# A change to a kernel

A Trainium2 kernel in Tile. Each change is traced through the code before it is run; then its result is given, and at the end why.

## The inputs

The reference program's inputs, by name, type and shape:

~~~text
x: float32 [6250, 256]
src: int32 [100000]
dst: int32 [100000]
edge_weight: float32 [100000]
L0_gnn_W0: float32 [256, 256]
L0_gnn_b0: float32 [256]
L0_gnn_g0: float32 [256]
L0_gnn_beta0: float32 [256]
L0_gnn_W1: float32 [256, 256]
L0_gnn_b1: float32 [256]
L0_gnn_g1: float32 [256]
L0_gnn_beta1: float32 [256]
L0_ffn_Wr: float32 [256, 8]
L0_ffn_br: float32 [8]
L0_ffn_ln_g: float32 [8, 256]
L0_ffn_ln_b: float32 [8, 256]
L0_ffn_W1: float32 [8, 256, 1024]
L0_ffn_b1: float32 [8, 1024]
L0_ffn_W2: float32 [8, 1024, 256]
L0_ffn_b2: float32 [8, 256]
L1_gnn_W_self: float32 [256, 256]
L1_gnn_b_self: float32 [256]
L1_gnn_W_msg: float32 [256, 256]
L1_gnn_b_msg: float32 [256]
L1_gnn_ln_gamma: float32 [256]
L1_gnn_ln_beta: float32 [256]
L1_ffn_attention_mask: float32 [8, 1, 1, 512]
L1_ffn_wr: float32 [256, 1]
L1_ffn_br: float32 [1]
L1_ffn_w1: float32 [256, 1024]
L1_ffn_b1: float32 [1024]
L1_ffn_w2: float32 [1024, 256]
L1_ffn_b2: float32 [256]
~~~

## The kernel

This version passes the check below. Parts that the changes do not touch are left out, as marked.

~~~python
from contextlib import ExitStack
import concourse.bass as bass
import concourse.tile as tile
from concourse import mybir
F32 = mybir.dt.float32
F16 = mybir.dt.float16
I32 = mybir.dt.int32
AF = mybir.ActivationFunctionType
OP = mybir.AluOpType
AX = mybir.AxisListType
PSUM = bass.MemoryType.PSUM
N = 6250
D = 256
E = 100000
P = 128
NB = 49
NPAD = NB * P
SB = 256
NI = 25
R = 18
NR = (E + R - 1) // R
JG = 7
NJG = NB // JG
IC = NI * R
SX = 16.0
SW = 64.0
EPS = 1e-5
FAR = 16384
NE = 8
HID = 1024
TB = 256
REG = NPAD + TB
NBLK = 56
ROW = 2 * D + 8
NPERM = NE * REG + TB
WC1 = 2 * 2 * HID + 16
WCOL = WC1 + 8 * 2 * D + D
C2 = (E + P - 1) // P
KK = N // 2 - 1
SMB = 11
LEAD = 7
# ... lines 42 to 47 stand in the diff
def bc_rows(ap, n):
    return bass.AP(tensor=ap.tensor, offset=ap.offset, ap=[[0, n], [1, ap.shape[1]]])
class K:
    def __init__(self, ctx, tc, A):
        self.ctx, self.tc, self.nc, self.A = ctx, tc, tc.nc, A
    def pool(self, name, bufs=1, psum=False):
        if psum:
            return self.tc.tile_pool(name=name, bufs=bufs, space=PSUM)
        return self.tc.tile_pool(name=name, bufs=bufs)
    def consts(self):
        nc = self.nc
        cp = self.cp = self.ctx.enter_context(self.pool("cp"))
        wk = self.ctx.enter_context(self.pool("cwk"))
        def iota(name, shape, pattern, base, cm, dt):
            f = cp.tile(shape, F32, name=name + "f")
            nc.gpsimd.iota(f, pattern=pattern, base=base, channel_multiplier=cm,
                           allow_small_or_imprecise_dtypes=True)
            if dt == F32:
                return f
            h = cp.tile(shape, F16, name=name)
            nc.vector.tensor_copy(h, f)
            return h
        self.pidx = iota("pidx", [P, 1], [[0, 1]], 0, 1, F32)
        jp = iota("jp", [P, P], [[1, P]], 0, -1, F32)
        self.jblk = iota("jblk", [P, NB], [[1, NB]], 0, 0, F32)
        self.iotaB = iota("iotaB", [P, NBLK], [[1, NBLK]], 0, 0, F32)
        self.iotaS = iota("iotaS", [P, SB], [[1, SB]], 0, 0, F16)
        self.identf = cp.tile([P, P], F32, name="identf")
        nc.vector.tensor_scalar(self.identf, jp, 0.0, None, op0=OP.is_equal)
        self.ident = cp.tile([P, P], F16, name="ident")
        nc.vector.tensor_scalar(self.ident, jp, 0.0, None, op0=OP.is_equal)
        self.stri = cp.tile([P, P], F16, name="stri")
        nc.vector.tensor_scalar(self.stri, jp, 0.0, None, op0=OP.is_gt)
        self.ltf = cp.tile([P, P], F32, name="ltf")
        nc.vector.tensor_scalar(self.ltf, jp, 0.0, None, op0=OP.is_lt)
        self.ones = cp.tile([P, P], F16, name="ones")
        nc.vector.memset(self.ones, 1.0)
        self.mhalf = cp.tile([P, 16], F32, name="mhalf")
        nc.vector.memset(self.mhalf, -0.5)
    def rsqrt(self, out, var, n, eps, scale=1.0):
        nc = self.nc
        t = self.wk.tile([P, n], F32, name=f"rs{n}")
        s2 = 1.0 / (scale * scale)
        nc.vector.tensor_scalar(t, var, s2, eps * s2, op0=OP.mult, op1=OP.add)
        nc.gpsimd.tensor_tensor(out, t, self.mhalf[:, :n], op=OP.pow)
    def norm0(self):
        nc, tc = self.nc, self.tc
        self.X0F = tc.dram_tile([NPAD, D], F32, name="X0F")
        self.wk = self.wk0
        G = JG
        for g in range(NB // G):
            xb = self.wk.tile([P, G, D], F32, name="xb", bufs=2)
            nc.sync.dma_start(xb, self.A["x"][g * G * P:(g + 1) * G * P, :].rearrange("(c p) f -> p c f", p=P))
            st = self.wk.tile([P, G, 6], F32, name="st0")
            mv = self.wk.tile([P, G, 2], F32, name="mv0")
            for c in range(G):
                nc.vector.bn_stats(st[:, c, :], xb[:, c, :])
                nc.vector.bn_aggr(mv[:, c, :], st[:, c, :])
            rs = self.wk.tile([P, G], F32, name="rs0")
            self.rsqrt(rs, mv[:, :, 1], G, EPS, SX)
            nm = self.wk.tile([P, G], F32, name="nm0")
            nc.vector.scalar_tensor_tensor(nm, mv[:, :, 0], -1.0, rs, op0=OP.mult, op1=OP.mult)
            xf = self.wk.tile([P, G, D], F32, name="xf", bufs=2)
            for c in range(G):
                nc.scalar.activation(xf[:, c, :], xb[:, c, :], AF.Identity, bias=nm[:, c:c + 1], scale=rs[:, c:c + 1])
            hs = self.x0hl[:, g * G:(g + 1) * G, :]
            nc.vector.tensor_copy(hs[:, :, 0:D], xf)
            nc.vector.tensor_sub(hs[:, :, D:2 * D], xf, hs[:, :, 0:D])
            nc.sync.dma_start(self.X0F[g * G * P:(g + 1) * G * P, :].rearrange("(c p) f -> p c f", p=P), xf)
        nc.vector.memset(self.x0hl[:, :, 2 * D:2 * D + 1], 1.0)
    def windows(self, pool, ps):
        nc, A = self.nc, self.A
        NH = A["heads"].shape[1]
        hi = pool.tile([P, NH], I32, name="hi")
        nc.sync.dma_start(hi, A["heads"])
        hf = pool.tile([P, NH], F32, name="hf")
        nc.vector.tensor_copy(hf, hi)
        edge = pool.tile([P, NB], F32, name="edge")
        nc.vector.tensor_scalar(edge, self.jblk, float(P), None, op0=OP.mult)
        cm = pool.tile([P, NB, NH], F32, name="cm")
        nc.vector.tensor_tensor(cm, bc(hf[:, None, :], [P, NB, NH]), bc(edge[:, :, None], [P, NB, NH]), op=OP.is_lt)
# ... lines 129 to 142 left out
    def bucket_consts(self, pool):
        nc = self.nc
        def iota(name, shape, pattern, base):
            f = pool.tile(shape, F32, name=name + "f", tag="iof")
            nc.gpsimd.iota(f, pattern=pattern, base=base, channel_multiplier=0, allow_small_or_imprecise_dtypes=True)
# ... lines 148 to 152 left out
    def buckets(self, pool, ps, g):
        nc = self.nc
        js = slice(g * JG, (g + 1) * JG)
# ... lines 156 to 160 left out
        sl = pool.tile([P, JG, R], F16, name="sl")
        nc.vector.scalar_tensor_tensor(sl, ti, -256.0, src, op0=OP.mult, op1=OP.add)
# ... lines 163 to 166 left out
        nc.vector.tensor_tensor(v, tj, bc(self.jblk[:, js, None], [P, JG, R]), op=OP.is_equal)
# ... lines 168 to 170 left out
        full = [P, JG, NI, R]
        nc.vector.tensor_tensor(B, bc(sb[:, :, None, :], full), bc(self.iotaI[:, None], full), op=OP.is_equal)
        BS = pool.tile([P, JG, 2 * NI, R], F16, name="BS")
        nc.vector.tensor_tensor(BS[:, :, 0:NI], B, bc(sl[:, :, None, :], full), op=OP.mult)
        nc.vector.tensor_tensor(BS[:, :, NI:2 * NI], B, bc(dl[:, :, None, :], full), op=OP.mult)
        po = ps.tile([P, JG, 2 * NI], F32, name="po")
        for t in range(JG):
# ... lines 178 to 188 left out
            nc.vector.tensor_tensor(oh, bc(rk[:, None, :], [P, P, R]), self.iotaL, op=OP.is_equal)
# ... lines 190 to 205 left out
    def split(self, out_hi, out_lo, src, scale, tmp):
        nc = self.nc
        nc.vector.tensor_scalar(out_hi, src, scale, None, op0=OP.mult)
        nc.vector.scalar_tensor_tensor(out_lo, src, scale, out_hi, op0=OP.mult, op1=OP.subtract)
# ... lines 210 to 240 left out
    def mp_pools(self, ctx, b=False):
# ... lines 242 to 244 left out
        self.px = ctx.enter_context(self.pool("px", 1, True))
        self.wa = ctx.enter_context(self.pool("wa", 3))
        self.wp = ctx.enter_context(self.pool("wp", 2))
    def p4_pools(self, ctx):
        self.pa = ctx.enter_context(self.pool("pa", 2, True))
        self.p4 = ctx.enter_context(self.pool("p4", 1, True))
        self.px = ctx.enter_context(self.pool("px4", 1, True))
        self.pf = ctx.enter_context(self.pool("pf", 2, True))
        self.py = ctx.enter_context(self.pool("py", 1, True))
        self.wr = ctx.enter_context(self.pool("wr", 1))
        self.w4 = ctx.enter_context(self.pool("w4", 1))
    def build(self, i, g):
        nc = self.nc
        js = slice(g * JG, (g + 1) * JG)
        d = self.wa.tile([P, P, JG], F16, name="dm")
        nc.vector.tensor_tensor(d, bc(self.slD[:, i, None, js], [P, P, JG]), self.iotaD, op=OP.is_equal)
        at = self.wa.tile([P, JG, SB], F16, name="at")
        for t in range(JG):
            if t % 2 == 0:
                p = self.pt.tile([P, 2, SB], F32, name="pa")
            s = self.wa.tile([P, SB], F16, name="sm", bufs=SMB)
            nc.vector.tensor_scalar(s, self.iotaS, self.slS[:, i, g * JG + t:g * JG + t + 1], None, op0=OP.is_equal)
            nc.tensor.matmul(p[:, t % 2, :], d[:, :, t], s, start=True, stop=True)
            if t % 2 or t == JG - 1:
                nc.scalar.copy(at[:, t - t % 2:t + 1, :], p[:, 0:t % 2 + 1, :])
            if t == JG - 1:
                nc.sync.dma_start(self.AT[i, :, js, :], at)
            yield at
    def apply(self, i, j, at, xhl, extra, acc):
        nc = self.nc
        for h in range(2):
            w = at[:, j % JG, h * P:(h + 1) * P]
# ... lines 277 to 287 left out
    def tr(self, uh):
        nc = self.nc
        pT = self.px.tile([P, 2, 2, P], F16, name="pT")
# ... lines 291 to 298 left out
    def linear(self, uT, W, brow):
        nc = self.nc
        ph = self.px.tile([P, D], F32, name="ph")
        nc.tensor.matmul(ph, self.ones, brow, start=True, stop=False)
        for k in range(2):
            for a, b in ((0, 0), (0, 1), (1, 0)):
                nc.tensor.matmul(ph, uT[:, a, k, :], W[:, k, b, :], start=False, stop=(k == 1 and a == 1))
        return ph
    def stats(self, ph, eps):
# ... lines 308 to 310 left out
        nc.vector.bn_stats(st, ph)
# ... lines 312 to 315 left out
    def spread(self, todo, n, gen, slots):
        for k in slots:
            todo.setdefault(n + k, []).append(gen)
    def run_todo(self, todo, n=None):
        for m in (sorted(todo) if n is None else [n]):
            for f in todo.pop(m, []):
                next(f, None)
    SLOTS_A = (-12, 9, 11, 13, 15, 17, 26, 28, 30, 32, 35)
    SLOTS_B = (-12, 1, 2, 6, 7, 11, 13, 14, 16, 17, 20, 21, 23, 24, 27, 30, 31, 33, 36, 38, 40, 43, 45)
    def layer_a(self):
        ats = {}
        def builds():
            for i in range(NI):
                for g in range(NJG):
                    for at in self.build(i, g):
                        ats[i, g] = at
                        yield
        b = builds()
        for _ in range(LEAD):
            next(b, None)
        prep = self.prep_experts()
        todo = {}
        for n in range(NI * NB):
            i, j = divmod(n, NB)
            if j == 0:
                acc = [self.pu.tile([P, D + 2], F32, name=f"acc{h}") for h in range(2)]
                for h in range(2):
                    if 2 * i + h < NB:
                        self.spread(todo, n + NB + 15 * h, self.post_a(2 * i + h, acc[h]), self.SLOTS_A)
            next(b, None)
            self.apply(i, j, ats[i, j // JG], self.x0hl, 1, acc)
            self.run_todo(todo, n)
            if n > 2 * NB and n % 8 == 0:
                next(prep, None)
        self.run_todo(todo)
        for _ in prep:
            pass
    def layer_b(self):
        nc = self.nc
        ats = {}
        def load(m):
            if m < NI * NJG:
                i, g = divmod(m, NJG)
                at = self.wa.tile([P, JG, SB], F16, name="at2", bufs=5)
                nc.sync.dma_start(at, self.AT[i, :, g * JG:(g + 1) * JG, :])
                ats[i, g] = at
        for m in range(4):
            load(m)
        todo = {}
        for n in range(NI * NB):
            i, j = divmod(n, NB)
            if j == 0:
                acc = [self.pu.tile([P, D + 2], F32, name=f"acc{h}") for h in range(2)]
                for h in range(2):
                    if 2 * i + h < NB:
                        self.spread(todo, n + NB + 24 * h, self.post_b(2 * i + h, acc[h]), self.SLOTS_B)
# ... lines 372 to 374 left out
            self.run_todo(todo, n)
        self.run_todo(todo)
    def post_a(self, blk, acc):
# ... lines 378 to 394 left out
        ph = self.linear(uT, self.W0, self.b0)
        yield
        t, mv = self.stats(ph, EPS * (SX * SW) ** 2)
        yield
        rs = wp.tile([P, 1], F32, name="rs")
        nc.gpsimd.tensor_tensor(rs, t, self.mhalf[:, :1], op=OP.pow)
        yield
        hn = wp.tile([P, D], F32, name="hn")
        nc.vector.tensor_scalar(hn, ph, mv[:, 0:1], rs, op0=OP.subtract, op1=OP.mult)
        yield
        nc.gpsimd.tensor_mul(hn, hn, self.g0)
        nc.gpsimd.tensor_add(hn, hn, self.be0)
        yield
        hh = wp.tile([P, D], F32, name="h")
        nc.scalar.activation(hh, hn, AF.Silu)
        nc.scalar.activation(self.x1hl[:, blk, 0:D], hh, AF.Copy, scale=SX)
        hs = wp.tile([P, D], F32, name="hs")
        nc.scalar.activation(hs, hh, AF.Copy, scale=SX)
        nc.gpsimd.tensor_sub(self.x1hl[:, blk, D:2 * D], hs, self.x1hl[:, blk, 0:D])
        nc.sync.dma_start(self.H1F[blk * P:(blk + 1) * P, :], hs)
    def post_b(self, blk, acc):
        nc, wp = self.nc, self.wp
        rows = slice(blk * P, (blk + 1) * P)
# ... lines 418 to 431 left out
        ph = self.linear(uT, self.W1, self.b1)
        yield
        t, mv = self.stats(ph, EPS * (SX * SW) ** 2)
        yield
        rs = wp.tile([P, 1], F32, name="rs")
        nc.gpsimd.tensor_tensor(rs, t, self.mhalf[:, :1], op=OP.pow)
        yield
        hn = wp.tile([P, D], F32, name="hn")
        nc.vector.tensor_scalar(hn, ph, mv[:, 0:1], rs, op0=OP.subtract, op1=OP.mult)
        yield
        nc.gpsimd.tensor_mul(hn, hn, self.g1)
        nc.gpsimd.tensor_add(hn, hn, self.be1)
        yield
        hh = wp.tile([P, D], F32, name="h")
        nc.scalar.activation(hh, hn, AF.Silu)
# ... lines 447 to 453 left out
        rs = wp.tile([P, 1], F32, name="rs")
        nc.gpsimd.tensor_tensor(rs, t, self.mhalf[:, :1], op=OP.pow)
        yield
        nm = wp.tile([P, 1], F32, name="nm")
        nc.vector.scalar_tensor_tensor(nm, mv[:, 0:1], -1.0, rs, op0=OP.mult, op1=OP.mult)
        xt = wp.tile([P, D], F32, name="xt")
        nc.scalar.activation(xt, x1, AF.Identity, bias=nm, scale=rs)
        yield
        t, mv = self.stats(xt, EPS)
        rs = wp.tile([P, 1], F32, name="rs")
        nc.gpsimd.tensor_tensor(rs, t, self.mhalf[:, :1], op=OP.pow)
        yield
        pX = self.px.tile([P, 2, P], F32, name="pX")
# ... lines 467 to 472 left out
        nc.vector.tensor_scalar(rs2, rs, SX, None, op0=OP.mult)
# ... lines 474 to 478 left out
        pr = self.px.tile([P, 24], F32, name="pr")
# ... lines 480 to 482 left out
        rf = wp.tile([P, ROW // 2], F32, name="row", bufs=3)
# ... lines 484 to 495 left out
        nc.vector.tensor_tensor(oh, bc(e2[:, :, None], [P, 2, 8]), bc(self.jblk[:, None, 0:8], [P, 2, 8]), op=OP.is_equal)
# ... lines 497 to 509 left out
        nc.vector.tensor_tensor(oh, oh, bc(t8[:, None, :], [P, 2, 8]), op=OP.mult)
        pf = wp.tile([P, 2], F32, name="pf")
        nc.vector.tensor_reduce(pf, oh, op=OP.add, axis=AX.X)
        pi = wp.tile([P, 2], I32, name="pi", bufs=3)
# ... lines 514 to 519 left out
        for k in range(2):
# ... lines 521 to 523 left out
            self.scat.append(st)
        yield
    def expert_bias(self, pool, ps):
        nc, A = self.nc, self.A
        lb = pool.tile([P, NE, 2], F32, name="elb", bufs=1)
        nc.sync.dma_start(lb, A["elb"])
        b1 = pool.tile([P, NE, 8], F32, name="eb1", bufs=1)
        nc.sync.dma_start(b1, A["eb1"])
        bo = pool.tile([P, NE, 8], F32, name="ebo", bufs=1)
# ... lines 533 to 535 left out
        for e in range(NE):
            f = pool.tile([P, 2, HID], F32, name="ebw", bufs=2)
            nc.sync.dma_start(f, A["ew1"][e].rearrange("(k p) h -> p k h", p=P))
            pb = ps.tile([P, 8], F32, name="pb", bufs=1)
# ... lines 540 to 546 left out
    def prep_experts(self):
# ... lines 548 to 553 left out
        for e in range(NE):
            for k in range(2):
# ... lines 556 to 560 left out
                nc.vector.scalar_tensor_tensor(h[:, 1], f, gs[:, e, k:k + 1], h[:, 0], op0=OP.mult, op1=OP.subtract)
# ... lines 562 to 572 left out
    def block_map(self, pool, ps):
# ... lines 574 to 592 left out
        full = [P, NBLK, 8]
        ge = pool.tile(full, F32, name="ge")
        nc.vector.tensor_tensor(ge, bc(self.iotaB[:, :, None], full), bc(cu[:, None, :], full), op=OP.is_ge)
        eb = pool.tile([P, NBLK], F32, name="eb")
        nc.vector.tensor_reduce(eb, ge, op=OP.add, axis=AX.X)
        nc.vector.tensor_tensor(ge, ge, bc(nb[:, None, :], full), op=OP.mult)
# ... lines 599 to 616 left out
    def experts(self):
        nc, tc = self.nc, self.tc
        W, XR, XT, HH, IDX, WT = {}, {}, {}, {}, {}, {}
        def load(b):
# ... lines 621 to 624 left out
            XR[b] = self.wx.tile([P, 2, ROW // 2], F32, name="xrw", bufs=4)
            nc.sync.dma_start(XR[b], self.PERM[bass.ds(r, TB), :].rearrange("(m p) c -> p m c", p=P))
            for n, (o, m) in enumerate(((0, WC1), (WC1, WCOL))):
                w = self.wx.tile([P, (m - o) // 2], F32, name=f"wt{n}", bufs=3)
                W[b, n] = w.bitcast(F16)
                nc.sync.dma_start(w, self.WPK[bass.ds(e, 1), :, o // 2:m // 2].rearrange("e p c -> p (e c)"))
        def turn(b):
# ... lines 632 to 641 left out
            XT[b] = self.wx.tile([P, 2, 2, TB], F16, name="xT", bufs=2)
# ... lines 643 to 649 left out
            WT[b] = self.wx.tile([P, 2], F32, name="wtok", bufs=3)
# ... lines 651 to 655 left out
            IDX[b] = self.wx.tile([P, 2], I32, name="ti", bufs=3)
            nc.vector.tensor_scalar(IDX[b], z, -1.0, None, op0=OP.add)
        def hidden(b):
            w = W[b, 0]
            bias = w[:, 4 * HID:WC1].bitcast(F32)
            HH[b] = self.wx.tile([P, 2, 8, TB], F16, name="hh", bufs=2)
            for c in range(0, 8, 2):
                ph = self.ph.tile([P, 2, TB], F32, name="ph")
                hf = self.wx.tile([P, 2, TB], F32, name="hf", bufs=3)
                for d in range(2):
                    n = 0
                    for k in range(2):
                        for a, q in ((0, 0), (0, 1), (1, 0)):
                            o = (k * 2 + q) * HID + (c + d) * P
                            nc.tensor.matmul(ph[:, d, :], w[:, o:o + P], XT[b][:, a, k, :], start=(n == 0), stop=(n == 5))
                            n += 1
                for d in range(2):
                    nc.scalar.activation(hf[:, d, :], ph[:, d, :], AF.Gelu, bias=bias[:, c + d:c + d + 1],
                                         scale=1.0 / (SX * SW))
                nc.vector.tensor_copy(HH[b][:, 0, c:c + 2, :], hf)
                nc.vector.tensor_sub(HH[b][:, 1, c:c + 2, :], hf, HH[b][:, 0, c:c + 2, :])
        def out(b):
            w, hh = W[b, 1], HH[b]
            for m in range(2):
                py = self.py.tile([P, D], F32, name="py")
# ... lines 681 to 686 left out
                y = self.wx.tile([P, D], F32, name="yo", bufs=4)
# ... lines 688 to 695 left out
        for b in range(NBLK + 1):
            if b < NBLK:
# ... lines 698 to 700 left out
                next(prep, None)
            if b:
                out(b - 1)
        for _ in prep:
            pass
    def prep4(self):
# ... lines 707 to 720 left out
        self.gam, self.bet = self.vec(b4, "gam"), self.vec(b4, "bet")
        self.wrv, self.brv = self.vec(b4, "wrv"), self.vec(b4, "brv")
# ... lines 723 to 725 left out
        self.b_sm = self.row2(b4, tw, ["bself", "bmsg"], SX * SW)
# ... lines 727 to 732 left out
        nc.vector.tensor_scalar(self.Wm, f, SW / SU, None, op0=OP.mult)
        self.Ws = b4.tile([P, 2, 2, D], F16, name="Ws")
        self.F1 = b4.tile([P, 2, 2, HID], F16, name="F1")
        self.F2 = b4.tile([P, 8, 2, D], F16, name="F2")
        for src, dst, k, c in [("wst", self.Ws, 2, 2)] + [("fw1", self.F1, 2, 1)] + [("fw2", self.F2, 8, 4)]:
            w = A[src].rearrange("(k p) n -> p k n", p=P)
            for o in range(0, k, c):
                f = tw.tile([P, c, w.shape[2]], F32, name=f"f{src}")
                nc.sync.dma_start(f, w[:, o:o + c, :])
                yield
                self.split(dst[:, o:o + c, 0], dst[:, o:o + c, 1], f, SW, None)
                yield
        f = tw.tile([P, P, OT], F32, name="iof")
        nc.gpsimd.iota(f, pattern=[[1, P], [0, OT]], base=0, channel_multiplier=0, allow_small_or_imprecise_dtypes=True)
        self.iotaO = b4.tile([P, P, OT], F16, name="iotaO")
        nc.vector.tensor_copy(self.iotaO, f)
        self.ws = b4.tile([P, NB], F32, name="ws")
        self.mask = b4.tile([P, NB], F32, name="mask")
    def norm2(self):
        nc = self.nc
        self.wk = self.w2
        for g in range(NB // JG):
            rows = slice(g * JG * P, (g + 1) * JG * P)
            xb = self.w2.tile([P, JG, D], F32, name="xb2", bufs=3)
            nc.sync.dma_start(xb, self.X1F[rows, :].rearrange("(c p) f -> p c f", p=P))
            st = self.w2.tile([P, JG, 6], F32, name="st2")
            mv = self.w2.tile([P, JG, 2], F32, name="mv2")
            for c in range(JG):
                nc.vector.bn_stats(st[:, c, :], xb[:, c, :])
                nc.vector.bn_aggr(mv[:, c, :], st[:, c, :])
            rs = self.w2.tile([P, JG], F32, name="rs2")
            self.rsqrt(rs, mv[:, :, 1], JG, EPS, SX)
            nm = self.w2.tile([P, JG], F32, name="nm2")
            nc.vector.scalar_tensor_tensor(nm, mv[:, :, 0], -1.0, rs, op0=OP.mult, op1=OP.mult)
            xf = self.w2.tile([P, JG, D], F32, name="xf2", bufs=2)
            for c in range(JG):
                nc.scalar.activation(xf[:, c, :], xb[:, c, :], AF.Identity, bias=nm[:, c:c + 1], scale=rs[:, c:c + 1])
            nc.scalar.dma_start(self.XN2[rows, :].rearrange("(c p) f -> p c f", p=P), xf)
    @staticmethod
    def chunk_range(j):
        import math
        per = E * P / N
        def slack(m):
            t = min(max(m * P / N, 0.0), 1.0)
            return 4.2 * math.sqrt(E * t * (1 - t)) + 32
        lo = max(0, math.floor((per * j - slack(j)) / P))
        hi = min(C2, math.ceil((per * (j + 1) + slack(j + 1)) / P))
        return lo, hi
    def flag2(self, pool, ps):
        nc = self.nc
        rng = [self.chunk_range(j) for j in range(NB)]
        lo = pool.tile([P, C2], F32, name="clo")
        hi = pool.tile([P, C2], F32, name="chi")
        runs = []
        for c in range(C2):
            js = [j for j in range(NB) if rng[j][0] <= c < rng[j][1]]
            v = (js[0] * P, (js[-1] + 1) * P)
            assert js == list(range(js[0], js[-1] + 1))
            if runs and runs[-1][2] == v:
                runs[-1][1] = c + 1
            else:
                runs.append([c, c + 1, v])
        for a, b, v in runs:
            nc.gpsimd.memset(lo[:, a:b], float(v[0]))
            nc.gpsimd.memset(hi[:, a:b], float(v[1]))
        pad = pool.tile([P, C2], F32, name="cpad")
        nc.vector.tensor_scalar(pad, self.dstf, float(FAR), None, op0=OP.is_equal)
        nc.vector.tensor_tensor(lo, self.dstf, lo, op=OP.is_ge)
        nc.vector.tensor_tensor(hi, self.dstf, hi, op=OP.is_lt)
        nc.vector.tensor_mul(lo, lo, hi)
        nc.vector.tensor_add(lo, lo, pad)
        c = pool.tile([P, 1], F32, name="fc2")
        nc.vector.tensor_reduce(c, lo, op=OP.add, axis=AX.X)
        ch = pool.tile([P, 1], F16, name="fh2")
        nc.vector.tensor_copy(ch, c)
        pf = ps.tile([P, 1], F32, name="pc")
        nc.tensor.matmul(pf, self.ones, ch, start=True, stop=True)
        self.fl2 = self.cp.tile([P, 1], I32, name="fl2")
        nc.vector.tensor_scalar(self.fl2, pf, float(C2 * P), None, op0=OP.is_equal)
    def rsq(self, out, v, n):
# ... lines 813 to 830 stand in the diff
            blocks += [(G, q) for q in range(n)]
        if agg is not None:
            for j, (G, q) in enumerate(blocks):
                if q == 0:
                    gen = self.group(G)
                    next(gen)
                u = self.w4.tile([P, D], F32, name="u4", bufs=2)
                nc.sync.dma_start(u, agg[j * P:(j + 1) * P, 0:D])
                nc.vector.tensor_scalar(u, u, SU, None, op0=OP.mult)
                for _ in self.post2(G, q, u):
                    pass
                if q == G["n"] - 1:
                    for _ in gen:
                        pass
            return
        rng = [self.chunk_range(j) for j in range(NB)]
        raw, ring, todo = {}, {}, {}
        nxt = [0, 0]
        def gathers(upto):
            while nxt[0] < min(upto, C2):
                c = nxt[0]
                raw[c] = self.wr.tile([P, D], F32, name="raw", bufs=RAW)
                nc.gpsimd.indirect_dma_start(out=raw[c], out_offset=None, in_=self.XN2,
                                             in_offset=bass.IndirectOffsetOnAxis(ap=self.srci[:, c:c + 1], axis=0))
                nxt[0] += 1
        def weighted(upto):
            while nxt[1] < min(upto, C2):
                c = nxt[1]
                gathers(c + RAW)
                t, w, f = self.wr.tile([P, 2, D], F16, name="rows", bufs=RING), self.w8[:, c:c + 1], raw.pop(c)
                nc.scalar.activation(t[:, 0, :], f, AF.Copy, scale=w)
                nc.vector.scalar_tensor_tensor(t[:, 1, :], f, w, t[:, 0, :], op0=OP.mult, op1=OP.subtract)
                ring[c] = t
                nxt[1] += 1
        hot = {}
        def onehots():
            for j in range(NB):
                lo, hi = rng[j]
                dr = self.w4.tile([P, 32], F16, name="dr", bufs=3)
# ... lines 870 to 884 stand in the diff
                gen = self.group(G)
                next(gen)
            lo, hi = rng[j]
# ... lines 888 to 921 stand in the diff
        u = agg
        if len(agg.shape) == 3:
            t = w4.tile([P, D], F32, name="t4")
# ... lines 925 to 931 stand in the diff
        for k in range(2):
            for a in range(2):
# ... lines 934 to 945 stand in the diff
            for a, b in ((0, 0), (0, 1), (1, 0)):
# ... lines 947 to 956 stand in the diff
        G["ph"] = self.p4.tile([P, 4, D], F32, name="ph4")
        G["st"] = w4.tile([P, 4, 6], F32, name="st4")
# ... lines 959 to 1026 stand in the diff
            pf = self.pf.tile([P, 4 * P], F32, name="pf4")
            m = 0
            for k in range(2):
                for a, b in ((0, 0), (0, 1), (1, 0)):
# ... lines 1031 to 1042 stand in the diff
            for c in range(8):
# ... lines 1044 to 1055 stand in the diff
        last = self.ws[:, NB - 1:NB]
        v = pool.tile([P, 1], F32, name="sv")
        nc.vector.tensor_scalar(v, self.pidx, float(N - (NB - 1) * P), None, op0=OP.is_lt)
        nb = pool.tile([P, 1], F32, name="snb")
        nc.vector.tensor_scalar(nb, v, -big, big, op0=OP.mult, op1=OP.add)
        nc.vector.tensor_mul(last, last, v)
        nc.vector.tensor_add(last, last, nb)
        key = pool.tile([P, 1], I32, name="skey")
        nc.vector.memset(key, 0)
        i16 = pool.tile([P, 15], I32, name="si16")
        nc.gpsimd.iota(i16, pattern=[[1, 15]], base=1, channel_multiplier=0)
        full = [P, 15, NB]
        def to_float(bits, key, n):
            s = pool.tile([P, n], I32, name=f"sb{n}")
            nc.vector.tensor_scalar(s, key, 31, -1, op0=OP.arith_shift_right, op1=OP.bitwise_xor)
            nc.vector.tensor_scalar(s, s, -2 ** 31, None, op0=OP.bitwise_or)
            nc.vector.tensor_tensor(bits, s, key, op=OP.bitwise_xor)
        for r in range(8):
            sh = 28 - 4 * r
            cand = pool.tile([P, 15], I32, name="scand")
            nc.vector.tensor_scalar(cand, i16, sh, None, op0=OP.logical_shift_left)
            nc.vector.tensor_tensor(cand, cand, bc(key, [P, 15]), op=OP.bitwise_or)
            th = pool.tile([P, 15], I32, name="sth")
            to_float(th, cand, 15)
            cm = pool.tile(full, F16, name="scm")
            nc.vector.tensor_tensor(cm, bc(self.ws[:, None, :], full), bc(th.bitcast(F32)[:, :, None], full), op=OP.is_ge)
            ct = pool.tile([P, 15], F16, name="sct")
            with nc.allow_low_precision(reason="counts up to 49 are exact"):
                nc.vector.tensor_reduce(ct, cm, op=OP.add, axis=AX.X)
            pc = ps.tile([P, 64], F32, name="pc")
            nc.tensor.matmul(pc[:, 0:15], self.ones, ct, start=True, stop=True)
            ok = pool.tile([P, 15], F32, name="sok")
            nc.vector.tensor_scalar(ok, pc[:, 0:15], float(KK), None, op0=OP.is_ge)
            m = pool.tile([P, 1], F32, name="sm")
            nc.vector.tensor_reduce(m, ok, op=OP.add, axis=AX.X)
            mi = pool.tile([P, 1], I32, name="smi")
            nc.vector.tensor_copy(mi, m)
            nc.vector.tensor_scalar(mi, mi, sh, None, op0=OP.logical_shift_left)
            nc.vector.tensor_tensor(key, key, mi, op=OP.bitwise_or)
        tb = pool.tile([P, 1], I32, name="stb")
        to_float(tb, key, 1)
        t = tb.bitcast(F32)
        gt = pool.tile([P, NB], F32, name="sgt")
        nc.vector.tensor_scalar(gt, self.ws, t, None, op0=OP.is_gt)
        eq = pool.tile([P, NB], F16, name="seq")
        nc.vector.tensor_scalar(eq, self.ws, t, None, op0=OP.is_equal)
        c1 = pool.tile([P, 1], F32, name="sc1")
        nc.vector.tensor_reduce(c1, gt, op=OP.add, axis=AX.X)
        c2 = pool.tile([P, 1], F16, name="sc2")
        nc.vector.tensor_copy(c2, c1)
        pc = ps.tile([P, 64], F32, name="pc")
        nc.tensor.matmul(pc[:, 63:64], self.ones, c2, start=True, stop=True)
        need = pool.tile([P, 1], F32, name="sneed")
        nc.vector.tensor_scalar(need, pc[:, 63:64], -1.0, float(KK), op0=OP.mult, op1=OP.add)
        pe = ps.tile([P, 64], F32, name="pc")
        nc.tensor.matmul(pe[:, 0:NB], self.ones, eq, start=True, stop=True)
        one = pool.tile([P, NB], F32, name="sone")
        nc.vector.memset(one, 1.0)
        inc = pool.tile([P, NB], F32, name="sinc")
        nc.vector.tensor_tensor_scan(inc, one, pe[:, 0:NB], 0.0, OP.mult, OP.add)
        nc.vector.tensor_tensor(inc, inc, pe[:, 0:NB], op=OP.subtract)
        pr = ps.tile([P, 64], F32, name="pc")
        nc.tensor.matmul(pr[:, 0:NB], self.stri, eq, start=True, stop=True)
        nc.vector.tensor_tensor(inc, inc, pr[:, 0:NB], op=OP.add)
        ok = pool.tile([P, NB], F32, name="sok2")
        nc.vector.tensor_scalar(ok, inc, need, None, op0=OP.is_lt)
        nc.vector.tensor_mul(ok, ok, eq)
        nc.vector.tensor_add(self.mask, gt, ok)
    def finish(self, pool, out):
        nc = self.nc
        for b in range(NB):
            o = pool.tile([P, D], F32, name="of", bufs=6)
            nc.vector.scalar_tensor_tensor(o, self.yw[:, b, :], self.mask[:, b:b + 1], self.base[:, b, :],
                                           op0=OP.mult, op1=OP.add)
            n = min(P, N - b * P)
            (nc.sync if b % 2 else nc.scalar).dma_start(out[b * P:b * P + n, :], o[0:n, :])
    def slow_agg(self, row, col, table, weighted):
        nc, tc = self.nc, self.tc
        with self.pool("sl", 1) as q, self.pool("slp", 1, True) as ps:
            z = q.tile([P, 10, 260], F32, name="z")
# ... lines 1136 to 1176 left out
    def slow_posts(self, post):
        for b in range(NB):
            acc = self.wp.tile([P, D + 1], F32, name="sacc")
            self.nc.sync.dma_start(acc, self.AGG[b * P:(b + 1) * P, 0:D + 1])
            for _ in post(b, acc):
                pass
def body(tc, A):
    with ExitStack() as ctx:
# ... lines 1185 to 1199 left out
        with ExitStack() as c1:
# ... lines 1201 to 1212 left out
            with k.pool("tw") as tw:
                k.W0 = k.lin_weights(big, tw, "w0t", SW)
                k.W1 = k.lin_weights(big, tw, "w1t", SW)
                k.b0 = k.row2(big, tw, ["b0"], SX * SW)
                k.b1 = k.row2(big, tw, ["b1"], SX * SW)
                k.g0, k.be0, k.g1, k.be1 = (k.vec(big, n) for n in ("g0", "be0", "g1", "be1"))
                f = tw.tile([P, P, JG], F32, name="idf")
                nc.gpsimd.iota(f, pattern=[[1, P], [0, JG]], base=1, channel_multiplier=0,
# ... lines 1221 to 1243 left out
            with k.pool("bx1") as bx1:
# ... lines 1245 to 1253 left out
                with cmp.Else(), ExitStack() as c2:
# ... lines 1255 to 1258 left out
                    for _ in k.prep_experts():
# ... lines 1260 to 1273 left out
        with ExitStack() as c1:
            b4 = k.b4 = c1.enter_context(k.pool("b4"))
            with ExitStack() as c2:
# ... lines 1277 to 1279 left out
                nc.gpsimd.iota(k.trash2, pattern=[[P, 2]], base=NPAD + 1, channel_multiplier=1,
                               allow_small_or_imprecise_dtypes=True)
                k.pt = c2.enter_context(k.pool("ptx", 1, True))
                k.ph = c2.enter_context(k.pool("phx", 4, True))
# ... lines 1284 to 1289 left out
            k.base = b4.tile([P, NB, D], F32, name="base")
# ... lines 1291 to 1307 left out
def layout(inputs):
# ... lines 1309 to 1315 left out
    dw = np.concatenate([dst, np.full(pad, FAR, dst.dtype)]).reshape(NR, R)
    win = np.concatenate([sw, dw], 1)
    tail = np.concatenate([np.zeros((P, R), src.dtype), np.full((P, R), FAR, dst.dtype)], 1)
    a["win"] = np.concatenate([win, tail], 0)
    nh = -(-NR // P)
    a["heads"] = np.concatenate([dw[:, 0], np.full(nh * P - NR, FAR, dst.dtype)]).reshape(P, nh)
# ... lines 1322 to 1324 left out
    for n in ("b0", "g0", "b1", "g1"):
# ... lines 1326 to 1333 left out
    fl = lambda t, v, n: np.concatenate([t, np.full(n - E, v, t.dtype)])
# ... lines 1335 to 1341 left out
    a["gam"], a["bet"] = g("L1_gnn_ln_gamma")[None], g("L1_gnn_ln_beta")[None]
    a["wrv"], a["brv"] = np.ascontiguousarray(g("L1_ffn_wr").T), g("L1_ffn_br")[None]
# ... lines 1344 to 1347 left out
def kernel(**inputs):
    import numpy as _np
    import concourse.bacc as _bacc
    from concourse.bass_utils import run_bass_kernel_spmd as _run
# ... lines 1352 to 1362 left out
~~~

## The check

Each version is built for the chip and then run in the instruction-level simulator with its race detector on. The run must end, and the outputs must be finite and agree with the reference within bounds. A version can fail by a data race, a semaphore race, a deadlock, NaN or inf, wrong values, a read of memory that it has not written, or a refusal by the build. The simulator fills memory that was never written with NaN and refuses most reads of bytes that still belong to an earlier tile. Tile gives a tile its slot at its first write; tiles of one tag take their slots in the order in which the code first writes them, while other ready work may be reordered; a deadlock over slots is found when the kernel is built.

## Change 1, to the kernel above

~~~diff
--- before.py
+++ after.py
@@ -42,6 +42,7 @@
 OT = 8
 RING = 44
 RAW = 10
+HOTS = 2
 SU = 8.0
 def bc(ap, shape):
     return ap.to_broadcast(shape)
@@ -813,18 +814,35 @@
         nc = self.nc
         i = self.w4.tile([P, n], I32, name=f"rqi{n}")
         nc.vector.tensor_scalar(i, v.bitcast(I32), 1, None, op0=OP.arith_shift_right)
+        yield 1
         nc.vector.tensor_scalar(i, i, -1.0, float(0x5F3759DF), op0=OP.mult, op1=OP.add)
+        nc.vector.tensor_scalar(v, v, -0.5, None, op0=OP.mult)
+        yield 1
         y = i.bitcast(F32)
         s = self.w4.tile([P, n], F32, name=f"rqs{n}")
         for _ in range(4):
             nc.vector.tensor_mul(s, y, y)
+            yield 1
             nc.vector.tensor_mul(s, s, v)
-            nc.vector.tensor_scalar(s, s, -0.5, 1.5, op0=OP.mult, op1=OP.add)
-            nc.vector.tensor_mul(out, y, s)
+            yield 1
+            nc.vector.scalar_tensor_tensor(out, s, 1.5, y, op0=OP.add, op1=OP.mult)
+            yield 1
             y = out
+    def acquire(self, name):
+        while name in self.locks:
+            yield 1
+        self.locks.add(name)
+    def at(self, todo, n, gen):
+        todo.setdefault(n, []).append(gen)
+    def tick(self, todo, n):
+        for gen in todo.pop(n, []):
+            d = next(gen, None)
+            if d:
+                self.at(todo, n + d, gen)
     GS = [4] * 12 + [1]
     def part4(self, agg=None):
         nc = self.nc
+        self.locks = set()
         blocks = []
         for g, n in enumerate(self.GS):
             G = {"g": g, "n": n, "b0": sum(self.GS[:g])}
@@ -870,15 +888,15 @@
                 nc.vector.tensor_scalar(dr[:, 0:hi - lo], self.dstf[:, lo:hi], float(-P * j), None, op0=OP.add)
                 for c0 in range(lo, hi, OT):
                     T = min(OT, hi - c0)
-                    d = self.w4.tile([P, P, OT], F16, name="d4", bufs=3)
+                    d = self.w4.tile([P, P, OT], F16, name="d4", bufs=HOTS + 2)
                     nc.vector.tensor_tensor(d[:, :, 0:T], bc(dr[:, None, c0 - lo:c0 - lo + T], [P, P, T]),
                                             self.iotaO[:, :, 0:T], op=OP.is_equal)
                     hot[j, c0] = d
                     yield
         hots = onehots()
-        next(hots)
+        for _ in range(HOTS):
+            next(hots)
         n = 0
-        busy = 0
         weighted(rng[0][1])
         for j, (G, q) in enumerate(blocks):
             if q == 0:
@@ -888,34 +906,26 @@
             nhi = rng[j + 1][1] if j + 1 < NB else C2
             pa = self.pa.tile([P, 2, D], F32, name="pa4")
             end = n + hi - lo
-            self.spread(todo, end, self.post2(G, q, pa), self.SLOTS_P)
+            self.at(todo, end - 6, self.post2(G, q, pa))
             if q == G["n"] - 1:
-                t = end + self.SLOTS_P[-1] + 1
-                sl = [t + k for k in self.SLOTS_G]
-                t = max(sl[-1] + 3, busy)
-                z = (G["n"] + 1) // 2
-                sl += [t + 2 * k for k in range(2 * z)]
-                t = sl[-1] + 2
-                sl += [t + 4 * k for k in range(8 + 2 * G["n"])]
-                busy = sl[-1] + 1
-                self.spread(todo, 0, gen, sl)
+                self.at(todo, end + 18, gen)
             for c in range(lo, hi):
                 if (c - lo) % OT == 0:
                     next(hots, None)
                     d = hot.pop((j, c))
                 weighted(hi + -(-(nhi - hi) * (c - lo + 1) // (hi - lo)))
                 nc.tensor.matmul(pa, d[:, :, (c - lo) % OT], ring[c], start=(c == lo), stop=(c == hi - 1))
-                self.run_todo(todo, n)
+                self.tick(todo, n)
                 n += 1
-        self.run_todo(todo)
-    SLOTS_P = (-6, 2, 4, 7, 12, 17)
-    SLOTS_G = (-8, 0, 1, 3, 6, 9, 14, 18, 20, 22)
+        while todo:
+            self.tick(todo, n)
+            n += 1
     def post2(self, G, q, agg):
         nc, w4 = self.nc, self.w4
         j = G["b0"] + q
         x = w4.tile([P, D], F32, name="xn4", bufs=2)
         nc.sync.dma_start(x, self.XN2[j * P:(j + 1) * P, :])
-        yield
+        yield 8
         xh = w4.tile([P, 2, D], F16, name="xh4")
         nc.scalar.copy(xh[:, 0, :], x)
         nc.vector.tensor_sub(xh[:, 1, :], x, xh[:, 0, :])
@@ -925,7 +935,8 @@
             nc.scalar.copy(t, agg[:, 0, :])
             u = w4.tile([P, D], F32, name="u4", bufs=2)
             nc.vector.tensor_tensor(u, t, agg[:, 1, :], op=OP.add)
-        yield
+        yield 2
+        yield from self.acquire("px")
         pT = self.px.tile([P, 2 * D], F32, name="pT")
         px = pT[:, 0:D].bitcast(F16).rearrange("p (a k c) -> p a k c", a=2, k=2)
         pu = pT[:, D:2 * D].rearrange("p (k c) -> p k c", k=2)
@@ -934,12 +945,15 @@
                 nc.tensor.transpose(px[:, a, k, :], xh[:, a, k * P:(k + 1) * P], self.ident)
         for k in range(2):
             nc.tensor.transpose(pu[:, k, :], u[:, k * P:(k + 1) * P], self.identf)
-        yield
+        yield 3
         xT = w4.tile([P, 2, 2, P], F16, name="xT4")
         nc.scalar.copy(xT, px)
         uT = w4.tile([P, 2, P], F32, name="uT4")
         nc.scalar.copy(uT, pu)
-        yield
+        self.locks.remove("px")
+        yield 5
+        if q == 0:
+            yield from self.acquire("ph")
         ph = G["ph"][:, q, :]
         nc.tensor.matmul(ph, self.ones, self.b_sm, start=True, stop=False, skip_group_check=True)
         for k in range(2):
@@ -947,10 +961,10 @@
                 nc.tensor.matmul(ph, xT[:, a, k, :], self.Ws[:, k, b, :], start=False, stop=False, skip_group_check=True)
         for k in range(2):
             nc.tensor.matmul(ph, uT[:, k, :], self.Wm[:, k, :], start=False, stop=(k == 1), skip_group_check=True)
-        yield
+        yield 5
         nc.vector.bn_stats(G["st"][:, q, :], ph)
+        yield 1
         nc.vector.bn_aggr(G["mv"][:, q, :], G["st"][:, q, :])
-        yield
     def group(self, G):
         nc, w4 = self.nc, self.w4
         n, b0 = G["n"], G["b0"]
@@ -959,68 +973,86 @@
         G["mv"] = w4.tile([P, 4, 2], F32, name="mv4")
         yield
         full = [P, n, D]
+        half = [slice(q, min(q + 2, n)) for q in range(0, n, 2)]
         sc = SX * SW
         x2 = w4.tile([P, 4, D], F32, name="x2g")
         x3 = x2[:, 0:n, :]
         nc.sync.dma_start(x3, self.X1F[b0 * P:(b0 + n) * P, :].rearrange("(c p) f -> p c f", p=P))
-        yield
         v = w4.tile([P, 4], F32, name="v4")
         nc.vector.tensor_scalar(v[:, 0:n], G["mv"][:, 0:n, 1], EPS * sc * sc, None, op0=OP.add)
+        yield 1
         rs = w4.tile([P, 4], F32, name="r4")
-        self.rsq(rs[:, 0:n], v[:, 0:n], n)
-        yield
+        yield from self.rsq(rs[:, 0:n], v[:, 0:n], n)
         hn = w4.tile([P, 4, D], F32, name="hn4")
         for q in range(n):
             nc.vector.tensor_scalar(hn[:, q, :], G["ph"][:, q, :], G["mv"][:, q, 0:1], rs[:, q:q + 1],
                                     op0=OP.subtract, op1=OP.mult)
+            yield 1
+        self.locks.remove("ph")
         h = hn[:, 0:n, :]
-        yield
-        nc.vector.tensor_tensor(h, h, bc(self.gam[:, None, :], full), op=OP.mult)
-        nc.vector.tensor_tensor(h, h, bc(self.bet[:, None, :], full), op=OP.add)
-        yield
+        for w, op in ((self.gam, OP.mult), (self.bet, OP.add)):
+            for i in half:
+                nc.vector.tensor_tensor(hn[:, i], hn[:, i], bc(w[:, None, :], [P, i.stop - i.start, D]), op=op)
+                yield 1
+        yield 2
         nc.scalar.activation(h, h, AF.Gelu)
-        yield
-        nc.vector.tensor_tensor(x3, x3, h, op=OP.add)
+        yield 4
         st = w4.tile([P, 4, 6], F32, name="st5")
         mv = w4.tile([P, 4, 2], F32, name="mv5")
+        for i in half:
+            nc.vector.tensor_tensor(x2[:, i], x2[:, i], hn[:, i], op=OP.add)
+            yield 1
         for q in range(n):
             nc.vector.bn_stats(st[:, q, :], x3[:, q, :])
+            yield 1
+        for q in range(n):
             nc.vector.bn_aggr(mv[:, q, :], st[:, q, :])
-        yield
+        yield 1
         s2 = 1.0 / (SX * SX)
         nc.vector.tensor_scalar(v[:, 0:n], mv[:, 0:n, 1], s2, EPS * s2, op0=OP.mult, op1=OP.add)
+        yield 1
         rs = w4.tile([P, 4], F32, name="r5")
-        self.rsq(rs[:, 0:n], v[:, 0:n], n)
+        yield from self.rsq(rs[:, 0:n], v[:, 0:n], n)
         nm = w4.tile([P, 4], F32, name="nm5")
         nc.vector.scalar_tensor_tensor(nm[:, 0:n], mv[:, 0:n, 0], -1.0, rs[:, 0:n], op0=OP.mult, op1=OP.mult)
-        yield
+        yield 1
         z = w4.tile([P, 4, D], F32, name="z4")
         zz = z[:, 0:n, :]
+        zh = w4.tile([P, 4, 2, D], F16, name="zh4")
         for q in range(n):
             nc.scalar.activation(z[:, q, :], x3[:, q, :], AF.Identity, bias=nm[:, q:q + 1], scale=rs[:, q:q + 1])
-        zh = w4.tile([P, 4, 2, D], F16, name="zh4")
+            if q % 2:
+                yield 1
+        yield 1
         nc.scalar.copy(zh[:, 0:n, 0, :], zz)
-        yield
-        nc.vector.tensor_tensor(zh[:, 0:n, 1, :], zz, zh[:, 0:n, 0, :], op=OP.subtract)
-        yield
-        nc.vector.scalar_tensor_tensor(self.base[:, b0:b0 + n, :], zz, 1.0 / SX, x3, op0=OP.mult, op1=OP.add)
-        sc1 = w4.tile([P, D], F32, name="scr4")
-        for q in range(n):
-            nc.vector.scalar_tensor_tensor(sc1, z[:, q, :], 1.0 / SX, self.wrv, op0=OP.mult, op1=OP.mult,
-                                           accum_out=self.ws[:, b0 + q:b0 + q + 1])
-        nc.vector.tensor_scalar(self.ws[:, b0:b0 + n], self.ws[:, b0:b0 + n], self.brv[:, 0:1], None, op0=OP.add)
-        yield
+        yield 3
+        for i in half:
+            nc.vector.tensor_tensor(zh[:, i, 1, :], z[:, i], zh[:, i, 0, :], op=OP.subtract)
+            yield 1
         zT = w4.tile([P, 2, 2, 4 * P], F16, name="zT4")
+        yield from self.acquire("ffn")
         for q in range(0, n, 2):
             m = min(2, n - q)
+            yield from self.acquire("px")
             pT = self.px.tile([P, 2 * D], F32, name="pT").bitcast(F16).rearrange("p (a k c) -> p a k c", a=2, k=2)
             for e in range(m):
                 for a in range(2):
                     for k in range(2):
                         nc.tensor.transpose(pT[:, a, k, e * P:(e + 1) * P], zh[:, q + e, a, k * P:(k + 1) * P], self.ident)
-            yield
+            yield 2
             nc.scalar.copy(zT[:, :, :, q * P:(q + m) * P], pT[:, :, :, 0:m * P])
-            yield
+            self.locks.remove("px")
+            yield 1
+        for i in half:
+            nc.vector.scalar_tensor_tensor(self.base[:, b0 + i.start:b0 + i.stop, :], z[:, i], 1.0 / SX, x2[:, i],
+                                           op0=OP.mult, op1=OP.add)
+            yield 1
+        sc1 = w4.tile([P, D], F32, name="scr4")
+        for q in range(n):
+            nc.vector.scalar_tensor_tensor(sc1, z[:, q, :], 1.0 / SX, self.wrv, op0=OP.mult, op1=OP.mult,
+                                           accum_out=self.ws[:, b0 + q:b0 + q + 1])
+            yield 1
+        nc.vector.tensor_scalar(self.ws[:, b0:b0 + n], self.ws[:, b0:b0 + n], self.brv[:, 0:1], None, op0=OP.add)
         N4 = n * P
         hh = w4.tile([P, 2, 8, 4 * P], F16, name="hh4")
         for c in range(8):
@@ -1031,12 +1063,15 @@
                     nc.tensor.matmul(pf[:, 0:N4], self.F1[:, k, b, c * P:(c + 1) * P], zT[:, a, k, 0:N4],
                                      start=(m == 0), stop=(m == 5))
                     m += 1
+                    if m == 3:
+                        yield 2
             hf = w4.tile([P, 4 * P], F32, name="hf4", bufs=2)
             act = dict(bias=self.fb1[:, c:c + 1], scale=1.0 / sc)
             nc.scalar.activation(hf[:, 0:N4], pf[:, 0:N4], AF.Gelu_apprx_tanh, **act)
             nc.scalar.activation(hh[:, 0, c, 0:N4], pf[:, 0:N4], AF.Gelu_apprx_tanh, **act)
             nc.vector.tensor_sub(hh[:, 1, c, 0:N4], hf[:, 0:N4], hh[:, 0, c, 0:N4])
-            yield
+            yield 1
+        yield 2
         for q in range(n):
             py = self.py.tile([P, D], F32, name="py4")
             nc.tensor.matmul(py, self.ones, self.fb2, start=True, stop=False)
@@ -1044,12 +1079,12 @@
                 for a, b in ((0, 0), (0, 1), (1, 0)):
                     nc.tensor.matmul(py, hh[:, a, c, q * P:(q + 1) * P], self.F2[:, c, b, :], start=False,
                                      stop=(c == 7 and a == 1))
-                if c == 3:
-                    yield
+                if c % 2:
+                    yield 2
             y = w4.tile([P, D], F32, name="yw4", bufs=2)
             nc.vector.tensor_scalar(y, py, self.ws[:, b0 + q:b0 + q + 1], 1.0 / SW, op0=OP.mult, op1=OP.mult)
             nc.sync.dma_start(self.YW[(b0 + q) * P:(b0 + q + 1) * P, :], y)
-            yield
+        self.locks.remove("ffn")
     def select(self, pool, ps):
         nc = self.nc
         big = -3.0e38
~~~

### Trace

1. The diff in order.
- `HOTS = 2`: prefetch depth of the one-hots.
- `rsq`: becomes a generator, scales `v` in place by -0.5, and fuses the last two operations of each Newton step. Tiles `rqi{n}` and `rqs{n}`.
- `acquire`, `at`, `tick`, `self.locks`: a scheduler driven by the yielded delay.
- `d4` goes to `HOTS + 2` = 4 buffers, and `next(hots)` runs twice.
- `part4`: `post2` is queued at `end - 6`, the group generator at `end + 18`, and a drain loop is added.
- `post2`: numbered yields, and locks "px" (PSUM tag `pT`) and "ph" (PSUM tag `ph4`). `bn_aggr` moves one tick after `bn_stats`, and the last yield is dropped.
- `group`: finer yields over `x2g`, `v4`, `r4`, `hn4`, `z4`, `zh4`, `zT4`, `hh4`, `pf4`, `py4`. `ws` and `base` move after the transposes, and lock "ffn" is added.

2. One-hots. Is a `d4` slot reused while still needed? Two tiles exist before block 0. The first trip makes a third and pops (0,0). In steady state there are two ahead and one in use, in four slots. The key (j, c0) is produced in consumption order, and `next(hots, None)` tolerates the end. `dr` has 3 buffers and at most two blocks are in play. The limit is kept. `d4` grows by 128*8*2 = 2 KiB per partition; the total cannot be formed from the printed lines.

3. `rsq` arithmetic. `i` is shifted from the bits of `v` before `nc.vector.tensor_scalar(v, v, -0.5, ...)`, so the seed is that of the true v. Then s = y*y*(-0.5v), and `scalar_tensor_tensor(out, s, 1.5, y, op0=OP.add, op1=OP.mult)` gives (s + 1.5)*y, the Newton step. On trips 2 to 4 `y` is `out`, read and written elementwise at the same address with equal shapes. `v` is rewritten before the second use, so its scaling does no harm. Both callers in `group` now use `yield from`, so the body does run. The values hold.

4. Ticks of the first group, by `chunk_range`. per = 100000*128/6250 = 2048.
- Block 0: slack(0) = 32, slack(1) about 220, so lo = 0 and hi = ceil(2268/128) = 18. `end` = 18.
- Block 1: lo = floor(1828/128) = 14, hi = ceil(4391/128) = 35, 21 chunks. `end` = 39.
- Block 2: slack(3) about 351, so lo = 29, hi = 51, 22 chunks. `end` = 61.
- Block 3: lo = 45, slack(4) about 396, hi = 68, 23 chunks. `end` = 84.

At n = 61, the start of block 3, the code calls `self.at(todo, end - 6, ...)`, which is tick 78, then `self.at(todo, end + 18, gen)`, which is tick 102.

5. The last `post2` of the group, q = 3. Tick 78: DMA of `x`, `yield 8`. Tick 86: `xh`, `t`, `u`, `yield 2`. Tick 88: acquire "px". Block 2's `post2` started at 55 and held px from 65 to 68, so it is free. Transposes, `yield 3`. Tick 91: copies, release, `yield 5`. Tick 96: matmuls into `ph` (only q = 0 acquires "ph"), `yield 5`. Tick 101: `bn_stats(G["st"][:, 3, :], ph)`, `yield 1`. Tick 102: `bn_aggr(G["mv"][:, 3, :], ...)`.

6. Does the group generator run before or after that `bn_aggr`? Both stand at tick 102. `at` appends to a list and `tick` walks `todo.pop(n, [])` in order. `gen` was appended while n = 61. `post2` is appended to `todo[102]` only during tick 101. In that list `gen` therefore stands ahead of block 3's `post2`, and `gen` goes first.

7. What does `gen` do at 102? `next(gen)` at q == 0 already took it to the bare `yield` after the allocation of `G["mv"]`. On resumption it issues the `x3` DMA and then, with no yield between (the old one is deleted), `nc.vector.tensor_scalar(v[:, 0:n], G["mv"][:, 0:n, 1], EPS * sc * sc, None, op0=OP.add)` with n = 4. That reads columns 0 to 3. Columns 0, 1 and 2 were written at ticks 36, 57 and 79. Column 3 is written by an instruction issued later in the same tick. Tile takes dependencies from trace order, so the pair becomes a write after a read, and no reordering can put the write first.

8. Could any other line have filled column 3? `mv4` is a fresh tile for group 0, and the only writer of `G["mv"]` is `bn_aggr` in `post2`. For group 0 those bytes are either never written or left by an earlier tile. For later groups the single slot of tag `mv4` holds the previous group's bytes, again another tile's data. Lock delay in `post2` only moves `bn_aggr` later. A middle block of about 27 chunks gives the same offsets: -6+8+2+3+5+5+1 = +18 against +18. The last group, n = 1, has the same collision on its column 0, unless locks make it wider. The `agg` path drains `post2` before `gen`, but the normal path is the one at issue; which branch calls it is left out.

9. Locks and the overlap of groups. A group of four takes about 130 ticks, against a period near 85 to 112. "ffn" is acquired about 60 ticks in and released at about 130. The next group reaches it at about 145 or later, and that lock covers `zT4` and `hh4`. `x2g` and `z4` are last read at about 68 and 72, before the next group's first writes at 85 or more. "ph" is released after the four `hn` reads at `end + 37`. The next group's q = 0 asks at about `end + 33` to `end + 40` and waits a few ticks at most, less than a block, so q = 1 does not overtake it. Each remove has its acquire. These order the PSUM tiles `pT` and `ph4` and give no cycle.

10. Group body order. `ws` is written by `accum_out` and adjusted before `y` reads it, and the `zh` halves are both written before the transposes. For n = 1 `half` is [slice(0,1)], which is legal. `pf` in two parts of three matmuls is one accumulation group in its own tile, so its `start` clears no other open group under the Trainium skill's page on PSUM.

11. Weighing. The arithmetic, slots and locks hold. The read of `G["mv"][:, 3, 1]` ahead of its only writer is fixed by list order, on every schedule. It is met first in group 0 at tick 102, before any output depends on it. The forecast is a refusal for reading bytes never written or still another tile's. Should the bytes read as NaN and be let through, they would enter `v`, `rs` and `hn` instead, which makes E the second choice.

Verdict before the run: it reads memory that it has not written, or goes out of bounds (chance of passing: 4 in 100).

### Result

The version deadlocked.

~~~text
DeadlockException: Deadlock detected!
Tile x2g_58477 (needed by I-58478, InstDMACopy from kernel.py::980) is waiting for a slot of tag 'x2g' (without tag= or offset=, a tile's tag is its name) of pool 'w4' (bufs=1); all of that tag's slots are held by x2g_58386.
Tile py4_58484 (needed by I-58485, InstMatmult from kernel.py::1077) is waiting for a slot of tag 'py4' (without tag= or offset=, a tile's tag is its name) of pool 'py' (bufs=1); all of that tag's slots are held by py4_58442.
Tile v4_58479 (needed by I-58480, InstTensorScalarPtr from kernel.py::982) is waiting for a slot of tag 'v4' (without tag= or offset=, a tile's tag is its name) of pool 'w4' (bufs=1); all of that tag's slots are held by v4_58388.
If the tiles on a line above must be live at the same time, raise bufs= for their tag or give some of them another tag.
  line 1394, in kernel: with tile.TileContext(nc) as tc:
~~~

## Trying a fix

`x2g` and `v4` have one slot each. Group 11's tiles (58386, 58388) are live when group 12 asks for 58477 and 58479. Block 48 has only 16 chunks (766 to 781), so `self.at(todo, end + 18, gen)` starts group 12 sixteen ticks after group 11, which reads `x2g` until about tick 72. Vector instruction I-58480 stands ahead of those reads and likely of group 10's `y`, whose read of `py4_58442` would free `py4_58484`. The fixed start set this off, against step 9's period. Steps 6 and 7 are also right: `gen` reads `G["mv"]` before `bn_aggr`, and "ph" delays group 12's `post2` further. The repair must order both: a count of finished `post2`, and a lock from the first `x2g` write through the `ws` adjustment. Larger `bufs` would leave the early read.

~~~diff
--- before.py
+++ after.py
@@ -966,4 +966,5 @@
         yield 1
         nc.vector.bn_aggr(G["mv"][:, q, :], G["st"][:, q, :])
+        G["done"] += 1
     def group(self, G):
         nc, w4 = self.nc, self.w4
@@ -972,5 +973,9 @@
         G["st"] = w4.tile([P, 4, 6], F32, name="st4")
         G["mv"] = w4.tile([P, 4, 2], F32, name="mv4")
-        yield
+        G["done"] = 0
+        yield
+        while G["done"] < n:
+            yield 1
+        yield from self.acquire("front")
         full = [P, n, D]
         half = [slice(q, min(q + 2, n)) for q in range(0, n, 2)]
@@ -1054,4 +1059,5 @@
             yield 1
         nc.vector.tensor_scalar(self.ws[:, b0:b0 + n], self.ws[:, b0:b0 + n], self.brv[:, 0:1], None, op0=OP.add)
+        self.locks.remove("front")
         N4 = n * P
         hh = w4.tile([P, 2, 8, 4 * P], F16, name="hh4")
~~~

Group 12 now issues its first `x2g` and `v4` writes after group 11's last uses, and every `mv` column is written before its read. The hold of about 72 ticks is shorter than a full group's period, so earlier groups should start one tick late. The holder of "front" waits only for "px" and "ffn", whose holders never ask for "front", so the locks close no cycle. No tile is added; the larger `d4` remains a space risk, as does a slot order in left-out code. Chance of passing: 83 in 100.

The patched version passed the check.

The run confirms that the three hunks together build and agree with the reference; the patched version was not run on a chip. It cures the fault but gives up part of the overlap of groups 11 and 12. The count and the lock were not tested apart, and moving the last group's start is another place to mend. The cause's "reads `x2g` until about tick 72" is false: `self.base` reads it last near tick 67. "The fixed start set this off" is also false: before the change, too, group 12's first `v4` write came sixteen ticks after group 11's. The finer yields carried group 11's own use of `v4` past that point.

## Why change 1 failed

The rule, from the check: a tile takes its slot at its first write. Where an engine issues its instructions in the order written, as under `tc.manual_schedule`, a first write that waits for the slot also holds back later work on its own engine; if the old tile's last use is among that work, neither can go.

Before the change, the second `rsq` stood at slot 14, ahead of the last group's first `v4` write at 16. The change leaves that write at 16 but moves group 11's second use of `v4` to about ticks 36 to 49, so on the vector engine the waiting write stands ahead of the uses that would free its slot. Its `x2g` load did come before the last reads of the old tile, but that load runs on another queue, and the vector reads could go on and free the slot.

On a chip. The build stops while the instructions are being ordered, so no program exists and nothing reaches a chip.

The trace in hindsight. Step 9 went wrong: "`x2g` and `z4` are last read at about 68 and 72, before the next group's first writes at 85 or more". It applied the four-block period to every group, although `GS = [4] * 12 + [1]` ends in a short one. Its "`end + 33` to `end + 40`" for the "ph" request fails likewise: group 12 asks at group 11's `end` + 28 and waits until about `end` + 37. So does "The next group reaches it at about 145 or later" for "ffn": group 12 would get there well before group 11 releases it. The step never compared `v4`, and no lock of the change covers `x2g` or `v4`.

The early read of `mv` found in steps 6 and 7 follows from the printed code, but the build stopped first, so no run shows its outcome. The patched version lacks it, since `while G["done"] < n` waits for the last `bn_aggr`. Step 11's "The arithmetic, slots and locks hold" was wrong about the slots, and its forecast of a refused read missed that a slot deadlock is found at build, before any simulated read.

To carry over. When generators are rescheduled by delays, compare the smallest gap between consecutive groups, the short last one included, with the lifetime of every single-buffer tag. Look first for a tag whose new first write is issued on an engine ahead of the old tile's last use on that same engine.
